# Pre-norm GATv2 graph attention block with residual and GELU feed-forward

A Trainium2 kernel in Tile, and a series of changes to it. Each change is traced through the code, then its result is given.

The kernel first finds, for each 128-node tile, the range of 512-edge chunks whose destinations can fall in it, and forms the mean edge attribute for the self loops. A node pass on ScalarE, VectorE, GpSimd and TensorE writes the layer-normed projections to `xl_dram`, `xr_sb` and the self-loop scores in `self_sb`. The main loop visits the 98 node tiles and runs a software pipeline over each tile's chunks: gathers and loads, scores on TensorE, then a running-maximum softmax that rescales `acc` and adds `s_ps`. In that loop the matmul outputs live in two PSUM pools, `ps2` with two buffers per tag and `ps1` with one, and dependencies tracked on the tiles order the engines. A last pass normalises `h_sb`, applies the GELU feed-forward and stores the sum with the residuals.

## The reference

~~~python
import numpy as np
import jax
import jax.numpy as jnp
def _softmax(x, axis=-1):
    return jax.nn.softmax(x, axis=axis)
def _gelu(x):
    return jax.nn.gelu(x, approximate=True)
def _silu(x):
    return jax.nn.silu(x)
def _sigmoid(x):
    return jax.nn.sigmoid(x)
def _layernorm(x, axis=-1, eps=1e-05):
    m = jnp.mean(x, axis=axis, keepdims=True)
    v = jnp.var(x, axis=axis, keepdims=True)
    return (x - m) / jnp.sqrt(v + eps)
def _scatter_add(tgt, idx, src, axis=0):
    return tgt.at[idx].add(src)
def _segment_sum(src, seg, n):
    return jax.ops.segment_sum(src, seg, n)
kernel_name = 'mk_gnn_preln_d1_gnn_r8_4f5d5f'
def setup_inputs(seed: int=0):
    np.random.seed(seed)
    _w = jnp.asarray
    def _rec_inputs():
        import jax
        import jax.numpy as jnp
        _gk = jax.random.key(seed)
        x = -0.000202 + 1 * jax.random.normal(jax.random.fold_in(_gk, 1), (12500, 128), jnp.float32)
        src = jax.random.randint(jax.random.fold_in(_gk, 2), (400000,), 0, 12500, jnp.int32)
        dst = jax.random.randint(jax.random.fold_in(_gk, 3), (400000,), 0, 12500, jnp.int32)
        _o = jnp.argsort(dst, stable=True)
        src = src[_o]
        dst = dst[_o]
        edge_attr_32 = 0.000298249 + 1.00014 * jax.random.normal(jax.random.fold_in(_gk, 11), (400000, 32), jnp.float32)
        return (x, src, dst, edge_attr_32)
    x, src, dst, edge_attr_32 = _rec_inputs()
    def _L0_gnn_setup():
        import jax, jax.numpy as jnp
        import numpy as np
        N = 6250
        E = 78125
        D = 128
        H = 8
        C = D // H
        DE = 32
        NEG_SLOPE = 0.2
        LN_EPS = 1e-05
        def _ln(x, g, b):
            mu = x.mean(-1, keepdims=True)
            var = ((x - mu) ** 2).mean(-1, keepdims=True)
            return (x - mu) * jax.lax.rsqrt(var + LN_EPS) * g + b
        def _gatv2(x, edge_index, edge_attr, W_l, W_r, W_e, att, bias):
            n = x.shape[0]
            loop = jnp.arange(n, dtype=edge_index.dtype)
            src = jnp.concatenate([edge_index[0], loop])
            dst = jnp.concatenate([edge_index[1], loop])
            ea = jnp.concatenate([edge_attr, jnp.broadcast_to(edge_attr.mean(0), (n, edge_attr.shape[1]))], 0)
            x_l = (x @ W_l).reshape(n, H, C)
            x_r = (x @ W_r).reshape(n, H, C)
            e = (ea @ W_e).reshape(-1, H, C)
            m = jax.nn.leaky_relu(x_l[src] + x_r[dst] + e, NEG_SLOPE)
            alpha = jnp.einsum('ehc,hc->eh', m, att)
            amax = jax.ops.segment_max(alpha, dst, num_segments=n)
            expa = jnp.exp(alpha - amax[dst])
            denom = jax.ops.segment_sum(expa, dst, num_segments=n)
            a = expa / (denom[dst] + 1e-16)
            out = jax.ops.segment_sum(x_l[src] * a[:, :, None], dst, num_segments=n)
            return out.reshape(n, D) + bias
        key = jax.random.key(seed)
        k = jax.random.split(key, 9)
        def gw(i, shape, fan_in):
            return jax.random.normal(k[i], shape, jnp.float32) / np.sqrt(fan_in).astype(np.float32)
        return {'x': jax.random.normal(k[0], (N, D), jnp.float32), 'edge_index': jax.random.randint(k[1], (2, E), 0, N, jnp.int32), 'edge_attr': jax.random.normal(k[2], (E, DE), jnp.float32), 'W_l': gw(3, (D, D), D), 'W_r': gw(4, (D, D), D), 'W_e': gw(5, (DE, D), DE), 'att': gw(6, (H, C), C), 'bias': jnp.zeros((D,), jnp.float32), 'ln1_g': jnp.ones((D,), jnp.float32), 'ln1_b': jnp.zeros((D,), jnp.float32), 'ln2_g': jnp.ones((D,), jnp.float32), 'ln2_b': jnp.zeros((D,), jnp.float32), 'W1': gw(7, (D, 2 * D), D), 'b1': jnp.zeros((2 * D,), jnp.float32), 'W2': gw(8, (2 * D, D), 2 * D), 'b2': jnp.zeros((D,), jnp.float32)}
    _L0_gnn_all = _L0_gnn_setup()
    _L0_gnn_in = {k: v for k, v in _L0_gnn_all.items() if k in ('W_l', 'W_r', 'W_e', 'att', 'bias', 'ln1_g', 'ln1_b', 'ln2_g', 'ln2_b', 'W1', 'b1', 'W2', 'b2')}
    del _L0_gnn_all
    return {'x': x, 'src': src, 'dst': dst, 'edge_attr_32': edge_attr_32, 'L0_gnn_W_l': _L0_gnn_in['W_l'], 'L0_gnn_W_r': _L0_gnn_in['W_r'], 'L0_gnn_W_e': _L0_gnn_in['W_e'], 'L0_gnn_att': _L0_gnn_in['att'], 'L0_gnn_bias': _L0_gnn_in['bias'], 'L0_gnn_ln1_g': _L0_gnn_in['ln1_g'], 'L0_gnn_ln1_b': _L0_gnn_in['ln1_b'], 'L0_gnn_ln2_g': _L0_gnn_in['ln2_g'], 'L0_gnn_ln2_b': _L0_gnn_in['ln2_b'], 'L0_gnn_W1': _L0_gnn_in['W1'], 'L0_gnn_b1': _L0_gnn_in['b1'], 'L0_gnn_W2': _L0_gnn_in['W2'], 'L0_gnn_b2': _L0_gnn_in['b2']}
def reference(x, src, dst, edge_attr_32, L0_gnn_W_l, L0_gnn_W_r, L0_gnn_W_e, L0_gnn_att, L0_gnn_bias, L0_gnn_ln1_g, L0_gnn_ln1_b, L0_gnn_ln2_g, L0_gnn_ln2_b, L0_gnn_W1, L0_gnn_b1, L0_gnn_W2, L0_gnn_b2):
    import jax
    import jax.numpy as jnp
    def _L0_gnn_ref(x, edge_index, edge_attr, W_l, W_r, W_e, att, bias, ln1_g, ln1_b, ln2_g, ln2_b, W1, b1, W2, b2):
        import jax, jax.numpy as jnp
        import numpy as np
        N = 6250
        E = 78125
        D = 128
        H = 8
        C = D // H
        DE = 32
        NEG_SLOPE = 0.2
        LN_EPS = 1e-05
        def _ln(x, g, b):
            mu = x.mean(-1, keepdims=True)
            var = ((x - mu) ** 2).mean(-1, keepdims=True)
            return (x - mu) * jax.lax.rsqrt(var + LN_EPS) * g + b
        def _gatv2(x, edge_index, edge_attr, W_l, W_r, W_e, att, bias):
            n = x.shape[0]
            loop = jnp.arange(n, dtype=edge_index.dtype)
            src = jnp.concatenate([edge_index[0], loop])
            dst = jnp.concatenate([edge_index[1], loop])
            ea = jnp.concatenate([edge_attr, jnp.broadcast_to(edge_attr.mean(0), (n, edge_attr.shape[1]))], 0)
            x_l = (x @ W_l).reshape(n, H, C)
            x_r = (x @ W_r).reshape(n, H, C)
            e = (ea @ W_e).reshape(-1, H, C)
            m = jax.nn.leaky_relu(x_l[src] + x_r[dst] + e, NEG_SLOPE)
            alpha = jnp.einsum('ehc,hc->eh', m, att)
            amax = jax.ops.segment_max(alpha, dst, num_segments=n)
            expa = jnp.exp(alpha - amax[dst])
            denom = jax.ops.segment_sum(expa, dst, num_segments=n)
            a = expa / (denom[dst] + 1e-16)
            out = jax.ops.segment_sum(x_l[src] * a[:, :, None], dst, num_segments=n)
            return out.reshape(n, D) + bias
        h = x + _gatv2(_ln(x, ln1_g, ln1_b), edge_index, edge_attr, W_l, W_r, W_e, att, bias)
        ff = jax.nn.gelu(_ln(h, ln2_g, ln2_b) @ W1 + b1, approximate=False) @ W2 + b2
        return h + ff
    edge_index = jnp.stack([src, dst])
    h = jnp.maximum(_layernorm(x, axis=-1), 0.0)
    x = x + _L0_gnn_ref(h, edge_index, edge_attr_32, L0_gnn_W_l, L0_gnn_W_r, L0_gnn_W_e, L0_gnn_att, L0_gnn_bias, L0_gnn_ln1_g, L0_gnn_ln1_b, L0_gnn_ln2_g, L0_gnn_ln2_b, L0_gnn_W1, L0_gnn_b1, L0_gnn_W2, L0_gnn_b2)
    return x
~~~

## The kernel

This version passes the check below.

~~~python
from contextlib import ExitStack
import numpy as np
import concourse.bacc as bacc
import concourse.bass as bass
import concourse.tile as tile
from concourse import mybir
from concourse._compat import with_exitstack
from concourse.bass import ds
from concourse.bass_utils import run_bass_kernel_spmd
from concourse.masks import make_identity
F32 = mybir.dt.float32
BF16 = mybir.dt.bfloat16
I32 = mybir.dt.int32
AF = mybir.ActivationFunctionType
OP = mybir.AluOpType
AX = mybir.AxisListType
PSUM = bass.MemoryType.PSUM
P = 128
H = 8
C = P // H
DE = 32
K = 4
CE = K * P
GT = 7
LO = 32
SLOPE = 0.2
EPS = 1e-5
FAR = 1e30
NO_NODE = 1 << 20
def row_bcast(ap, n):
    return bass.AP(tensor=ap.tensor, offset=ap.offset, ap=[[0, P], [1, n]])
def column(ap):
    return bass.AP(tensor=ap.tensor, offset=ap.offset, ap=[[1, P], [1, 1]])
def norm_scale(nc, pool, stats, n):
    rstd = pool.tile([P, n], F32, name="rstd")
    nc.vector.tensor_scalar(rstd, stats[:, :, 1], EPS, None, op0=OP.add)
    nc.scalar.activation(rstd, rstd, AF.Sqrt)
    nc.vector.reciprocal(rstd, rstd)
    nmr = pool.tile([P, n], F32, name="nmr")
    nc.vector.scalar_tensor_tensor(nmr, stats[:, :, 0], -1.0, rstd, op0=OP.mult, op1=OP.mult)
    return rstd, nmr
def node_stats(nc, pool, x, n):
    stats = pool.tile([P, n, 2], F32, name="stats")
    for t in range(n):
        s6 = pool.tile([P, 6], F32, name="s6")
        nc.vector.bn_stats(s6, x[:, t, :])
        nc.vector.bn_aggr(stats[:, t, :], s6)
    return stats
@with_exitstack
def tile_gnn(
    ctx: ExitStack,
    tc: tile.TileContext,
    n_edges: int,
    x,
    src,
    dst,
    dst_tiles,
    ea_t,
    w_l,
    w_r,
    w_e,
    att,
    bias,
    ln1_g,
    ln1_b,
    ln2_g,
    ln2_b,
    w1,
    b1,
    w2,
    b2,
    out,
):
    nc = tc.nc
    NT = x.shape[0] // P
    NCH = dst.shape[0] // CE
    NG = NT // GT
    CPP = 7
    CP = NCH // CPP
    x_t = x.rearrange("(t p) f -> p t f", p=P)
    out_t = out.rearrange("(t p) f -> p t f", p=P)
    const = ctx.enter_context(tc.tile_pool(name="const", bufs=1))
    keep = ctx.enter_context(tc.tile_pool(name="keep", bufs=1))
    dram = ctx.enter_context(tc.tile_pool(name="dram", bufs=1, space=bass.MemoryType.DRAM))
    xl_dram = dram.tile([NT * P, P], F32, name="xl_dram")
    xl_t = xl_dram.rearrange("(t p) f -> p t f", p=P)
    h_sb = keep.tile([P, NT, P], F32, name="h_sb")
    xr_sb = keep.tile([P, NT, P], F32, name="xr_sb")
    self_sb = keep.tile([P, NT, H], F32, name="self_sb")
    src_sb = keep.tile([P, NCH * K], I32, name="src_sb")
    dst_sb = keep.tile([P, NCH * K], F32, name="dst_sb")
    range_sb = keep.tile([1, 2, NT], I32, name="range_sb")
    ident = const.tile([P, P], F32, name="ident")
    make_identity(nc, ident)
    wlr = const.tile([P, 2, P], F32, name="wlr")
    nc.scalar.dma_start(wlr[:, 0, :], w_l)
    nc.scalar.dma_start(wlr[:, 1, :], w_r)
    we4 = const.tile([P, P], F32, name="we4")
    for q in range(P // DE):
        nc.scalar.dma_start(we4[q * DE : (q + 1) * DE, :], w_e)
    w1_sb = const.tile([P, 2 * P], F32, name="w1_sb")
    nc.scalar.dma_start(w1_sb, w1)
    w2_sb = const.tile([P, 2, P], F32, name="w2_sb")
    nc.scalar.dma_start(w2_sb, w2.rearrange("(k p) f -> p k f", p=P))
    cols = const.tile([P, 7], F32, name="cols")
    for i, v in enumerate((ln1_g, ln1_b, ln2_g, ln2_b, att, b1[0:P], b1[P : 2 * P])):
        nc.scalar.dma_start(cols[:, i : i + 1], column(v))
    g1_c, b1n_c, g2_c, b2n_c, att_c = (cols[:, i : i + 1] for i in range(5))
    att_r = const.tile([P, P], F32, name="att_r")
    nc.scalar.dma_start(att_r, row_bcast(att, P))
    bias_r = const.tile([P, P], F32, name="bias_r")
    nc.scalar.dma_start(bias_r, row_bcast(bias, P))
    b2_r = const.tile([P, P], F32, name="b2_r")
    nc.scalar.dma_start(b2_r, row_bcast(b2, P))
    iota_n = const.tile([P, P], F32, name="iota_n")
    nc.gpsimd.iota(iota_n, pattern=[[1, P]], base=0, channel_multiplier=0, allow_small_or_imprecise_dtypes=True)
    iota_p = const.tile([P, 1], F32, name="iota_p")
    nc.gpsimd.iota(iota_p, pattern=[[0, 1]], base=0, channel_multiplier=1, allow_small_or_imprecise_dtypes=True)
    node0 = const.tile([P, NT], F32, name="node0")
    nc.gpsimd.iota(node0, pattern=[[P, NT]], base=0, channel_multiplier=0, allow_small_or_imprecise_dtypes=True)
    attbd = const.tile([P, LO + H], F32, name="attbd")
    pick = const.tile([LO + H, H, P], BF16, name="pick")
    with tc.tile_pool(name="build", bufs=1) as build:
        fh = build.tile([P, H], F32, name="fh")
        nc.gpsimd.iota(fh, pattern=[[-C, H]], base=0, channel_multiplier=1, allow_small_or_imprecise_dtypes=True)
        below = build.tile([P, H], F32, name="below")
        nc.vector.tensor_scalar(below, fh, float(C), None, op0=OP.is_lt)
        nc.vector.scalar_tensor_tensor(fh, fh, 0.0, below, op0=OP.is_ge, op1=OP.mult)
        nc.vector.memset(attbd, 0.0)
        nc.vector.tensor_scalar(attbd[:, 0:H], fh, att_c, None, op0=OP.mult)
        nc.vector.tensor_scalar(attbd[:, LO : LO + H], fh, att_c, None, op0=OP.mult)
        kh = build.tile([LO + H, H, P], F32, name="kh")
        nc.gpsimd.iota(
            kh, pattern=[[-1, H], [0, P]], base=0, channel_multiplier=1, allow_small_or_imprecise_dtypes=True
        )
        high = build.tile([LO + H, H, P], F32, name="high")
        nc.vector.tensor_scalar(high, kh, 0.0, None, op0=OP.is_equal)
        nc.vector.scalar_tensor_tensor(pick, kh, float(LO), high, op0=OP.is_equal, op1=OP.add)
    nc.sync.dma_start(src_sb, src)
    with tc.tile_pool(name="rng", bufs=1) as rng, tc.tile_pool(name="rng_ps", bufs=1, space=PSUM) as rng_ps:
        di = rng.tile([P, NCH * K], I32, name="di")
        nc.sync.dma_start(di, dst_tiles)
        nc.vector.tensor_copy(dst_sb, di)
        dc = rng.tile([CP, CPP, CE], I32, name="dc")
        nc.sync.dma_start(dc, dst.rearrange("(p k e) -> p k e", k=CPP, e=CE))
        low = rng.tile([CP, CPP], F32, name="low")
        nc.vector.tensor_reduce(low, dc, AX.X, OP.min)
        top = rng.tile([CP, CPP], F32, name="top")
        nc.vector.tensor_reduce(top, dc, AX.X, OP.max)
        after = rng.tile([CP, CPP], F32, name="after")
        nc.gpsimd.iota(after, pattern=[[1, CPP]], base=1, channel_multiplier=CPP, allow_small_or_imprecise_dtypes=True)
        before = rng.tile([CP, CPP], F32, name="before")
        nc.vector.tensor_scalar(before, after, -1.0, float(NCH + 1), op0=OP.mult, op1=OP.add)
        node1 = rng.tile([CP, NT], F32, name="node1")
        nc.vector.tensor_scalar(node1, node0[:CP], float(P), None, op0=OP.add)
        ends = rng.tile([CP, 2, NT], F32, name="ends")
        nc.vector.memset(ends, 0.0)
        for k in range(CPP):
            m = rng.tile([CP, NT], F32, name="m", bufs=2)
            nc.vector.tensor_scalar(m, node1, low[:, k : k + 1], None, op0=OP.is_gt)
            nc.vector.scalar_tensor_tensor(m, node0[:CP], top[:, k : k + 1], m, op0=OP.is_le, op1=OP.mult)
            for i, v in enumerate((before, after)):
                nc.vector.scalar_tensor_tensor(
                    ends[:, i, :], m, v[:, k : k + 1], ends[:, i, :], op0=OP.mult, op1=OP.max
                )
        ends_row = rng.tile([1, 2, NT], F32, name="ends_row")
        for i in range(2):
            ps = rng_ps.tile([NT, CP], F32, name="ps")
            nc.tensor.transpose(ps, ends[:, i, :], ident[:CP, :CP])
            best = rng.tile([NT, 1], F32, name="best", bufs=2)
            nc.vector.tensor_reduce(best, ps, AX.X, OP.max)
            row = rng_ps.tile([1, NT], F32, name="row")
            nc.tensor.transpose(row, best, ident[:NT, :NT])
            nc.vector.tensor_copy(ends_row[:, i, :], row)
        first = rng.tile([1, NT], F32, name="first")
        nc.vector.tensor_scalar(first, ends_row[:, 0, :], -1.0, float(NCH), op0=OP.mult, op1=OP.add)
        num = rng.tile([1, NT], F32, name="num")
        nc.vector.tensor_sub(num, ends_row[:, 1, :], first)
        nc.vector.tensor_scalar(range_sb[:, 1, :], num, 0.0, None, op0=OP.max)
        nc.vector.tensor_scalar(range_sb[:, 0, :], first, float(NCH - 1), None, op0=OP.min)
    el_r = const.tile([P, P], F32, name="el_r")
    Q = P // DE
    EQ = NCH * CE // Q
    NL = next(n for n in range(1, EQ + 1) if EQ % n == 0 and EQ // n <= 3584)
    W = EQ // NL
    with tc.tile_pool(name="mean", bufs=3) as mean, tc.tile_pool(name="mean1", bufs=1) as mean1, tc.tile_pool(
        name="mean_ps", bufs=1, space=PSUM
    ) as mean_ps:
        part = mean1.tile([P, NL], F32, name="part")
        for i in range(NL):
            t = mean.tile([P, W], F32, name="t")
            for q in range(Q):
                nc.sync.dma_start(t[q * DE : (q + 1) * DE, :], ea_t[:, q * EQ + i * W : q * EQ + (i + 1) * W])
            nc.vector.tensor_reduce(part[:, i : i + 1], t, AX.X, OP.add)
        tot = mean1.tile([P, 1], F32, name="tot")
        nc.vector.tensor_reduce(tot, part, AX.X, OP.add)
        nc.vector.tensor_scalar(tot, tot, 1.0 / n_edges, None, op0=OP.mult)
        tot_b = mean1.tile([P, P], F32, name="tot_b")
        nc.vector.tensor_copy(tot_b, tot.to_broadcast([P, P]))
        el_ps = mean_ps.tile([P, P], F32, name="el_ps")
        nc.tensor.matmul(el_ps, tot_b, we4, start=True, stop=True)
        nc.vector.tensor_copy(el_r, el_ps)
    with tc.tile_pool(name="node", bufs=2) as node, tc.tile_pool(name="node_ps", bufs=2, space=PSUM) as node_ps:
        for g in range(NG):
            ts = slice(g * GT, (g + 1) * GT)
            xg = node.tile([P, GT, P], F32, name="xg")
            nc.scalar.dma_start(xg, x_t[:, ts, :])
            rstd, nmr = norm_scale(nc, node, node_stats(nc, node, xg, GT), GT)
            hg = h_sb[:, ts, :]
            for t in range(GT):
                nc.scalar.activation(
                    hg[:, t, :], xg[:, t, :], AF.Relu, bias=nmr[:, t : t + 1], scale=rstd[:, t : t + 1]
                )
            rstd, nmr = norm_scale(nc, node, node_stats(nc, node, hg, GT), GT)
            xlg = node.tile([P, GT, P], F32, name="xlg")
            for t in range(GT):
                hn = node.tile([P, P], F32, name="hn")
                nc.scalar.activation(
                    hn, hg[:, t, :], AF.Identity, bias=nmr[:, t : t + 1], scale=rstd[:, t : t + 1]
                )
                tp = node_ps.tile([P, P], F32, name="tp")
                nc.tensor.transpose(tp, hn, ident)
                hT = node.tile([P, P], F32, name="hT")
                nc.vector.tensor_scalar(hT, tp, g1_c, b1n_c, op0=OP.mult, op1=OP.add)
                lr = node_ps.tile([P, 2, P], F32, name="lr")
                nc.tensor.matmul(lr, hT, wlr, start=True, stop=True)
                nc.scalar.copy(xlg[:, t, :], lr[:, 0, :])
                nc.vector.tensor_copy(xr_sb[:, g * GT + t, :], lr[:, 1, :])
            nc.sync.dma_start(xl_t[:, ts, :], xlg)
            z = node.tile([P, GT, P], F32, name="z")
            nc.gpsimd.tensor_add(z, xlg, xr_sb[:, ts, :])
            nc.gpsimd.tensor_add(z, z, el_r[:, None, :].to_broadcast([P, GT, P]))
            nc.vector.scalar_tensor_tensor(z, z, SLOPE, z, op0=OP.mult, op1=OP.max)
            nc.vector.tensor_mul(z, z, att_r[:, None, :].to_broadcast([P, GT, P]))
            nc.vector.tensor_reduce(
                self_sb[:, ts, :].rearrange("p t h -> p (t h)"),
                z.rearrange("p t (h c) -> p (t h) c", c=C),
                AX.X,
                OP.add,
            )
    with ExitStack() as es:
        once = es.enter_context(tc.tile_pool(name="once", bufs=1))
        pipe_pool = es.enter_context(tc.tile_pool(name="pipe", bufs=1))
        work = es.enter_context(tc.tile_pool(name="work", bufs=2))
        ps2 = es.enter_context(tc.tile_pool(name="ps2", bufs=2, space=PSUM))
        ps1 = es.enter_context(tc.tile_pool(name="ps1", bufs=1, space=PSUM))
        base = once.tile([P, 1], F32, name="base")
        nid = once.tile([P, 1], F32, name="nid")
        xr_n = once.tile([P, P], F32, name="xr_n")
        xl_n = once.tile([P, P], F32, name="xl_n")
        top_n = once.tile([P, H], F32, name="top_n")
        acc = once.tile([P, H, C + 1], F32, name="acc")
        with tc.For_i(0, NT) as t:
            first = nc.values_load(range_sb[0:1, 0, ds(t, 1)], min_val=0, max_val=NCH - 1)
            num = nc.values_load(range_sb[0:1, 1, ds(t, 1)], min_val=0, max_val=NCH)
            nc.sync.dma_start(xl_n, xl_t[:, ds(t, 1), :].rearrange("p t f -> p (t f)"))
            nc.vector.tensor_copy(base, node0[:, ds(t, 1)])
            nc.vector.tensor_add(nid, iota_p, base)
            nc.scalar.copy(xr_n, xr_sb[:, ds(t, 1), :].rearrange("p t f -> p (t f)"))
            nc.vector.tensor_copy(top_n, self_sb[:, ds(t, 1), :].rearrange("p t h -> p (t h)"))
            nc.vector.memset(acc, 1.0)
            nc.vector.tensor_copy(acc[:, :, 0:C], xl_n.rearrange("p (h c) -> p h c", c=C))
            def load(pipe, i):
                c = nc.s_assert_within(
                    first + i, 0, NCH - 1, skip_runtime_bounds_check_because="first + num is at most NCH"
                )
                idx = work.tile([P, K], I32, name="idx")
                nc.gpsimd.tensor_copy(idx, src_sb[:, ds(c * K, K)])
                xs = pipe.intermediate_tile([P, K * P], F32, name="xs")
                for j in range(K):
                    nc.gpsimd.indirect_dma_start(
                        out=xs[:, j * P : (j + 1) * P],
                        out_offset=None,
                        in_=xl_dram,
                        in_offset=bass.IndirectOffsetOnAxis(ap=idx[:, j : j + 1], axis=0),
                    )
                db = pipe.intermediate_tile([P, CE], I32, name="db")
                nc.sync.dma_start(db, dst[ds(c * CE, CE)].partition_broadcast(P))
                ea = pipe.intermediate_tile([DE, CE], F32, name="ea")
                nc.sync.dma_start(ea, ea_t[:, ds(c * CE, CE)])
                d = pipe.intermediate_tile([P, K], F32, name="d")
                nc.vector.tensor_scalar(d, dst_sb[:, ds(c * K, K)], base, None, op0=OP.subtract)
                return xs, db, ea, d
            def score(pipe, i, loaded):
                xs, db, ea, d = loaded
                ne = pipe.intermediate_tile([P, CE], F32, name="ne")
                nc.vector.tensor_scalar(ne, db, nid, None, op0=OP.is_equal)
                far = work.tile([P, CE], F32, name="far")
                nc.scalar.activation(far, ne, AF.Copy, bias=-FAR, scale=FAR)
                en = pipe.intermediate_tile([P, K, P], F32, name="en")
                nc.vector.tensor_tensor(
                    en,
                    iota_n[:, None, :].to_broadcast([P, K, P]),
                    d[:, :, None].to_broadcast([P, K, P]),
                    op=OP.is_equal,
                )
                out_d = work.tile([P, K], F32, name="out_d")
                nc.vector.tensor_scalar(out_d, d, 0.0, None, op0=OP.is_lt)
                nc.vector.scalar_tensor_tensor(out_d, d, float(P), out_d, op0=OP.is_ge, op1=OP.add)
                z = ps2.tile([P, CE], F32, name="z")
                nc.tensor.matmul(z, xr_n, ne, start=True, stop=False)
                nc.tensor.matmul(z, we4[0:DE, :], ea, start=False, stop=False)
                for j in range(K):
                    js = slice(j * P, (j + 1) * P)
                    nc.tensor.matmul(z[:, js], xs[:, js], ident, start=False, stop=(j == K - 1))
                zs = work.tile([P, CE], F32, name="zs")
                nc.scalar.activation(zs, z, AF.Copy, scale=SLOPE)
                m = work.tile([P, CE], F32, name="m")
                nc.vector.tensor_tensor(m, z, zs, op=OP.max)
                al_ps = ps1.tile([P, K, H], F32, name="al_ps")
                for j in range(K):
                    nc.tensor.matmul(
                        al_ps[:, j, :], m[:, j * P : (j + 1) * P], attbd[:, 0:H], start=True, stop=True
                    )
                al = pipe.intermediate_tile([P, K, H], F32, name="al")
                nc.vector.scalar_tensor_tensor(
                    al, out_d[:, :, None].to_broadcast([P, K, H]), -FAR, al_ps, op0=OP.mult, op1=OP.add
                )
                at_ps = ps2.tile([LO + H, CE], F32, name="at_ps")
                nc.tensor.matmul(at_ps, attbd, m, start=True, stop=True)
                at = work.tile([LO + H, CE], BF16, name="at")
                nc.scalar.copy(at, at_ps)
                nc.vector.tensor_sub(at[LO:], at_ps[LO:], at[LO:])
                mx = pipe.intermediate_tile([P, H], F32, name="mx")
                for h in range(H):
                    ab = ps2.tile([P, CE], F32, name="ab")
                    nc.tensor.matmul(ab, pick[:, h, :], at, start=True, stop=True)
                    junk = work.tile([P, CE], BF16, name="junk")
                    nc.vector.tensor_tensor_reduce(
                        junk, ab, far, 1.0, -FAR, op0=OP.add, op1=OP.max, accum_out=mx[:, h : h + 1]
                    )
                xk = pipe.intermediate_tile([P, K * P], F32, name="xk")
                nc.scalar.copy(xk, xs)
                return xk, ne, en, al, mx
            def collect(pipe, i, scored):
                xs, ne, en, al, mx = scored
                new = work.tile([P, H], F32, name="new")
                nc.vector.tensor_max(new, top_n, mx)
                old = work.tile([P, H], F32, name="old")
                nc.vector.tensor_sub(old, top_n, new)
                nc.scalar.activation(old, old, AF.Exp)
                nc.vector.tensor_copy(top_n, new)
                mx_ps = ps1.tile([P, K, H], F32, name="mx_ps", tag="al_ps")
                for j in range(K):
                    nc.tensor.matmul(mx_ps[:, j, :], ne[:, j * P : (j + 1) * P], new, start=True, stop=True)
                w = work.tile([P, K, H], F32, name="w")
                nc.vector.tensor_sub(w, al, mx_ps)
                v = work.tile([P, K * H, C + 1], F32, name="v")
                nc.scalar.activation(v[:, :, C], w.rearrange("p k h -> p (k h)"), AF.Exp)
                nc.vector.tensor_mul(
                    v[:, :, 0:C],
                    xs.rearrange("p (kh c) -> p kh c", c=C),
                    v[:, :, C : C + 1].to_broadcast([P, K * H, C]),
                )
                s_ps = ps1.tile([P, H, C + 1], F32, name="s_ps")
                for j in range(K):
                    nc.tensor.matmul(
                        s_ps, en[:, j, :], v[:, j * H : (j + 1) * H, :], start=(j == 0), stop=(j == K - 1)
                    )
                nc.vector.tensor_mul(acc, acc, old[:, :, None].to_broadcast([P, H, C + 1]))
                nc.vector.tensor_add(acc, acc, s_ps)
            tc.For_i_pipelined([load, score, collect], 0, num, pool=pipe_pool, unroll=4)
            den = once.tile([P, H], F32, name="den")
            nc.vector.tensor_scalar(den, acc[:, :, C], 1e-16, None, op0=OP.add)
            nc.vector.reciprocal(den, den)
            o = once.tile([P, P], F32, name="o")
            nc.vector.tensor_mul(
                o.rearrange("p (h c) -> p h c", c=C), acc[:, :, 0:C], den[:, :, None].to_broadcast([P, H, C])
            )
            nc.vector.tensor_add(o, o, bias_r)
            h_n = h_sb[:, ds(t, 1), :].rearrange("p t f -> p (t f)")
            nc.vector.tensor_add(h_n, h_n, o)
    with tc.tile_pool(name="ff", bufs=2) as ff, tc.tile_pool(name="ff_ps", bufs=2, space=PSUM) as ff_ps:
        rstds = ff.tile([P, NT], F32, name="rstds", bufs=1)
        nmrs = ff.tile([P, NT], F32, name="nmrs", bufs=1)
        for g in range(NG):
            ts = slice(g * GT, (g + 1) * GT)
            rstd, nmr = norm_scale(nc, ff, node_stats(nc, ff, h_sb[:, ts, :], GT), GT)
            nc.vector.tensor_copy(rstds[:, ts], rstd)
            nc.vector.tensor_copy(nmrs[:, ts], nmr)
        for t0 in range(0, NT, K):
            n = min(K, NT - t0)
            ts = slice(t0, t0 + n)
            xg = ff.tile([P, K, P], F32, name="xg")
            nc.sync.dma_start(xg[:, :n, :], x_t[:, ts, :])
            nc.gpsimd.tensor_add(xg[:, :n, :], xg[:, :n, :], h_sb[:, ts, :])
            nc.gpsimd.tensor_add(xg[:, :n, :], xg[:, :n, :], b2_r[:, None, :].to_broadcast([P, n, P]))
            tp = ff_ps.tile([P, K, P], F32, name="tp")
            for i in range(n):
                hn = ff.tile([P, P], F32, name="hn")
                nc.scalar.activation(
                    hn,
                    h_sb[:, t0 + i, :],
                    AF.Identity,
                    bias=nmrs[:, t0 + i : t0 + i + 1],
                    scale=rstds[:, t0 + i : t0 + i + 1],
                )
                nc.tensor.transpose(tp[:, i, :], hn, ident)
            hT = ff.tile([P, K, P], F32, name="hT")
            nc.vector.tensor_scalar(hT[:, :n, :], tp[:, :n, :], g2_c, b2n_c, op0=OP.mult, op1=OP.add)
            gel = ff.tile([P, 2, K, P], F32, name="gel")
            for k in range(2):
                u_ps = ff_ps.tile([P, K, P], F32, name="u_ps")
                nc.tensor.matmul(
                    u_ps[:, :n, :], w1_sb[:, k * P : (k + 1) * P], hT[:, :n, :], start=True, stop=True
                )
                nc.scalar.activation(gel[:, k, :n, :], u_ps[:, :n, :], AF.Gelu, bias=cols[:, 5 + k : 6 + k])
            y_ps = ff_ps.tile([P, K, P], F32, name="y_ps")
            for i in range(n):
                for k in range(2):
                    nc.tensor.matmul(
                        y_ps[:, i, :], gel[:, k, i, :], w2_sb[:, k, :], start=(k == 0), stop=(k == 1)
                    )
            y = ff.tile([P, K, P], F32, name="y")
            nc.vector.tensor_add(y[:, :n, :], xg[:, :n, :], y_ps[:, :n, :])
            nc.scalar.dma_start(out_t[:, ts, :], y[:, :n, :])
def kernel(
    x,
    src,
    dst,
    edge_attr_32,
    L0_gnn_W_l,
    L0_gnn_W_r,
    L0_gnn_W_e,
    L0_gnn_att,
    L0_gnn_bias,
    L0_gnn_ln1_g,
    L0_gnn_ln1_b,
    L0_gnn_ln2_g,
    L0_gnn_ln2_b,
    L0_gnn_W1,
    L0_gnn_b1,
    L0_gnn_W2,
    L0_gnn_b2,
):
    x, src, dst, ea = (np.asarray(a) for a in (x, src, dst, edge_attr_32))
    n_nodes, n_edges = x.shape[0], src.shape[0]
    n_pad = -(-n_nodes // (P * GT)) * P * GT
    e_pad = -(-n_edges // (CE * 7)) * CE * 7
    x_in = np.zeros((n_pad, P), x.dtype)
    x_in[:n_nodes] = x
    src_in = np.zeros(e_pad, src.dtype)
    src_in[:n_edges] = src
    dst_in = np.full(e_pad, NO_NODE, dst.dtype)
    dst_in[:n_edges] = dst
    ea_in = np.zeros((DE, e_pad), ea.dtype)
    ea_in[:, :n_edges] = ea.T
    ins = {
        "x": x_in,
        "src": np.ascontiguousarray(src_in.reshape(-1, P).T),
        "dst": dst_in,
        "dst_tiles": np.ascontiguousarray(dst_in.reshape(-1, P).T),
        "ea_t": ea_in,
        "w_l": L0_gnn_W_l,
        "w_r": L0_gnn_W_r,
        "w_e": L0_gnn_W_e,
        "att": np.asarray(L0_gnn_att).reshape(-1),
        "bias": L0_gnn_bias,
        "ln1_g": L0_gnn_ln1_g,
        "ln1_b": L0_gnn_ln1_b,
        "ln2_g": L0_gnn_ln2_g,
        "ln2_b": L0_gnn_ln2_b,
        "w1": L0_gnn_W1,
        "b1": L0_gnn_b1,
        "w2": L0_gnn_W2,
        "b2": L0_gnn_b2,
    }
    nc = bacc.Bacc("TRN2", target_bir_lowering=False, num_devices=1)
    arrays, args = {}, {}
    for name, a in ins.items():
        a = np.ascontiguousarray(a)
        arrays[f"in_{name}"] = a
        args[name] = nc.dram_tensor(f"in_{name}", a.shape, mybir.dt.from_np(a.dtype), kind="ExternalInput").ap()
    out = nc.dram_tensor("out", (n_pad, P), F32, kind="ExternalOutput").ap()
    with tile.TileContext(nc) as tc:
        tile_gnn(tc, n_edges, out=out, **args)
    r = run_bass_kernel_spmd(nc, [arrays], core_ids=[0])
    return r.results[0]["out"][:n_nodes]
~~~

## The check

Each version is built for the chip and then run in the instruction-level simulator with its race detector on. The run must end, and the outputs must be finite and agree with the reference within bounds. A version can fail by a data race (a PSUM bank conflict among them), a semaphore race, a deadlock, NaN or inf, wrong values, a read of memory that it has not written, or a refusal by the build. The simulator fills memory that was never written with NaN and refuses most reads of bytes that still belong to an earlier tile. Tile gives a tile its slot at its first write; tiles of one tag take their slots in the order in which the code first writes them, while other ready work may be reordered; a deadlock over slots is found when the kernel is built.

## Change 1, to the kernel above

~~~diff
--- before.py
+++ after.py
@@ -340,7 +340,7 @@
                 nc.vector.tensor_sub(old, top_n, new)
                 nc.scalar.activation(old, old, AF.Exp)
                 nc.vector.tensor_copy(top_n, new)
-                mx_ps = ps1.tile([P, K, H], F32, name="mx_ps", tag="al_ps")
+                mx_ps = ps1.tile([P, K, H], F32, name="mx_ps")
                 for j in range(K):
                     nc.tensor.matmul(mx_ps[:, j, :], ne[:, j * P : (j + 1) * P], new, start=True, stop=True)
                 w = work.tile([P, K, H], F32, name="w")
~~~

The tag "al_ps" is removed from mx_ps in collect, so mx_ps takes a slot of its own in ps1 instead of sharing that of al_ps. Two things are to be checked: whether the slots of ps2 and ps1 together fit in the eight PSUM banks, and whether each read of al_ps and mx_ps sees only the values its own matmuls wrote.

`ps2` is opened with `bufs=2` and holds three tags: `z`, `at_ps` and `ab`. Each row is `CE` = 512 fp32 values, 2048 bytes, so three tags times two buffers take six banks. `ps1` has `bufs=1`. With `name="mx_ps"` and no tag it now holds three tags: `al_ps` (128 bytes a row), `mx_ps` (128) and `s_ps` (8 × 17 × 4 = 544). A PSUM tile is padded to a whole bank, so small rows save nothing, and `ps1` takes three.

The pools `rng_ps`, `mean_ps` and `node_ps` have left their `with` blocks, and `ff_ps` opens later, so only these two count. The Trainium skill's page "PSUM — Partial Sum Buffer" gives eight banks per partition. Six and three are nine, and `ps1`, opened second, does not fit.

On the other point, of these two PSUM tiles `al` reads `al_ps` and `w` reads `mx_ps`, and each read follows its own tile's four `start=True` matmuls. The values would be right, but allocation of `ps1` fails while the kernel is built.

Verdict: the build refuses it.

Result: the version was refused by the build.

~~~text
ValueError: Not enough space for pool "ps1" with 6 kb per partition, max_allocated=0 in MemoryType.PSUM. There was 2 banks left
  Pool allocated at kernel.py:246
  line 476, in kernel: tile_gnn(tc, n_edges, out=out, **args)
~~~

## Change 2, to the kernel above

~~~diff
--- before.py
+++ after.py
@@ -281,13 +281,13 @@
                 d = pipe.intermediate_tile([P, K], F32, name="d")
                 nc.vector.tensor_scalar(d, dst_sb[:, ds(c * K, K)], base, None, op0=OP.subtract)
                 return xs, db, ea, d
-            def score(pipe, i, loaded):
+            def compute(pipe, i, loaded):
                 xs, db, ea, d = loaded
-                ne = pipe.intermediate_tile([P, CE], F32, name="ne")
+                ne = work.tile([P, CE], F32, name="ne")
                 nc.vector.tensor_scalar(ne, db, nid, None, op0=OP.is_equal)
                 far = work.tile([P, CE], F32, name="far")
-                nc.scalar.activation(far, ne, AF.Copy, bias=-FAR, scale=FAR)
-                en = pipe.intermediate_tile([P, K, P], F32, name="en")
+                nc.vector.tensor_scalar(far, db, nid, -FAR, op0=OP.not_equal, op1=OP.mult)
+                en = work.tile([P, K, P], F32, name="en")
                 nc.vector.tensor_tensor(
                     en,
                     iota_n[:, None, :].to_broadcast([P, K, P]),
@@ -312,16 +312,16 @@
                     nc.tensor.matmul(
                         al_ps[:, j, :], m[:, j * P : (j + 1) * P], attbd[:, 0:H], start=True, stop=True
                     )
-                al = pipe.intermediate_tile([P, K, H], F32, name="al")
+                al = work.tile([P, K, H], F32, name="al")
                 nc.vector.scalar_tensor_tensor(
                     al, out_d[:, :, None].to_broadcast([P, K, H]), -FAR, al_ps, op0=OP.mult, op1=OP.add
                 )
-                at_ps = ps2.tile([LO + H, CE], F32, name="at_ps")
+                at_ps = ps1.tile([LO + H, CE], F32, name="at_ps")
                 nc.tensor.matmul(at_ps, attbd, m, start=True, stop=True)
                 at = work.tile([LO + H, CE], BF16, name="at")
                 nc.scalar.copy(at, at_ps)
                 nc.vector.tensor_sub(at[LO:], at_ps[LO:], at[LO:])
-                mx = pipe.intermediate_tile([P, H], F32, name="mx")
+                mx = work.tile([P, H], F32, name="mx")
                 for h in range(H):
                     ab = ps2.tile([P, CE], F32, name="ab")
                     nc.tensor.matmul(ab, pick[:, h, :], at, start=True, stop=True)
@@ -329,18 +329,13 @@
                     nc.vector.tensor_tensor_reduce(
                         junk, ab, far, 1.0, -FAR, op0=OP.add, op1=OP.max, accum_out=mx[:, h : h + 1]
                     )
-                xk = pipe.intermediate_tile([P, K * P], F32, name="xk")
-                nc.scalar.copy(xk, xs)
-                return xk, ne, en, al, mx
-            def collect(pipe, i, scored):
-                xs, ne, en, al, mx = scored
                 new = work.tile([P, H], F32, name="new")
                 nc.vector.tensor_max(new, top_n, mx)
                 old = work.tile([P, H], F32, name="old")
                 nc.vector.tensor_sub(old, top_n, new)
                 nc.scalar.activation(old, old, AF.Exp)
                 nc.vector.tensor_copy(top_n, new)
-                mx_ps = ps1.tile([P, K, H], F32, name="mx_ps", tag="al_ps")
+                mx_ps = ps1.tile([P, K, H], F32, name="mx_ps")
                 for j in range(K):
                     nc.tensor.matmul(mx_ps[:, j, :], ne[:, j * P : (j + 1) * P], new, start=True, stop=True)
                 w = work.tile([P, K, H], F32, name="w")
@@ -359,7 +354,7 @@
                     )
                 nc.vector.tensor_mul(acc, acc, old[:, :, None].to_broadcast([P, H, C + 1]))
                 nc.vector.tensor_add(acc, acc, s_ps)
-            tc.For_i_pipelined([load, score, collect], 0, num, pool=pipe_pool, unroll=4)
+            tc.For_i_pipelined([load, compute], 0, num, pool=pipe_pool, unroll=2)
             den = once.tile([P, H], F32, name="den")
             nc.vector.tensor_scalar(den, acc[:, :, C], 1e-16, None, op0=OP.add)
             nc.vector.reciprocal(den, den)
~~~

Score and collect become one stage, compute, with work tiles in place of intermediate tiles, far computed from db, at_ps moved to ps1, an untagged mx_ps and unroll=2. Two things are to be checked: whether the slots of ps2 and ps1 fit in eight PSUM banks, and whether far is 0 where db equals nid and -FAR elsewhere.

`ps2` now holds two tags, `z` and `ab`, each 512 fp32 values wide, or one 2 KiB bank; two buffers each make four banks. `ps1` holds `al_ps`, `at_ps`, `mx_ps` and `s_ps`, one padded bank each, so four more. The sum is eight, the number the Trainium skill's page "PSUM — Partial Sum Buffer" gives per partition. The single slots can be reused every chunk: all readers of each tile, such as `nc.scalar.copy(at, at_ps)` and the `tensor_sub` after it, stand in the same call of `compute`.

In `far`, `not_equal` yields 0 where `db` equals `nid` and 1 elsewhere, and the multiplication by `-FAR` gives -0 or -1e30. Adding -0 leaves `ab` unchanged. Node ids and the padding id `1 << 20` stay below 2^24, so the fp32 comparison is exact.

Merging the stages keeps the running maximum in order: `new` and `old` read `top_n` before `nc.vector.tensor_copy(top_n, new)` writes it. `xs` is now read directly by the product that fills `v`, inside the stage that receives it.

Verdict: it passes the check.

Result: the version passed the check.

## Change 3, on top of change 2

~~~diff
--- before.py
+++ after.py
@@ -316,7 +316,7 @@
                 nc.vector.scalar_tensor_tensor(
                     al, out_d[:, :, None].to_broadcast([P, K, H]), -FAR, al_ps, op0=OP.mult, op1=OP.add
                 )
-                at_ps = ps1.tile([LO + H, CE], F32, name="at_ps")
+                at_ps = ps2.tile([LO + H, CE], F32, name="at_ps")
                 nc.tensor.matmul(at_ps, attbd, m, start=True, stop=True)
                 at = work.tile([LO + H, CE], BF16, name="at")
                 nc.scalar.copy(at, at_ps)
~~~

The tile at_ps is taken from ps2, which has two buffers per tag, instead of from ps1, which has one. Two things are to be checked: whether both reads of at_ps that form at are done before its slot is written again, and whether the slots of ps2 and ps1 together fit in the eight PSUM banks.

`at_ps` is written by one matmul and read twice in the same call of `compute`: by `nc.scalar.copy(at, at_ps)` and by `nc.vector.tensor_sub(at[LO:], at_ps[LO:], at[LO:])`. Its slot is released only after every accessor, and the dependencies on the tile hold a later matmul into that slot back until both reads are done. The reads are safe with one buffer or two.

`ps2` has `bufs=2`, and with `at_ps` it holds three tags: `z`, `at_ps` and `ab`. Each row is 512 fp32 values, 2048 bytes, one bank. `at_ps` spans only `LO + H` = 40 partitions, but its row still fills a bank. Three tags times two buffers make six banks.

`ps1` still holds `al_ps`, `mx_ps` and `s_ps`, since `mx_ps` carries no shared tag in the version it starts from. Their rows are 128, 128 and 544 bytes, each padded to a bank, so `ps1` takes three. Six plus three is nine against eight banks, and the build cannot place `ps1`.

Verdict: the build refuses it.

Result: the version was refused by the build.

~~~text
ValueError: Not enough space for pool "ps1" with 6 kb per partition, max_allocated=0 in MemoryType.PSUM. There was 2 banks left
  Pool allocated at kernel.py:246
  line 471, in kernel: tile_gnn(tc, n_edges, out=out, **args)
~~~

## Change 4, on top of change 2

~~~diff
--- before.py
+++ after.py
@@ -313,9 +313,7 @@
                         al_ps[:, j, :], m[:, j * P : (j + 1) * P], attbd[:, 0:H], start=True, stop=True
                     )
                 al = work.tile([P, K, H], F32, name="al")
-                nc.vector.scalar_tensor_tensor(
-                    al, out_d[:, :, None].to_broadcast([P, K, H]), -FAR, al_ps, op0=OP.mult, op1=OP.add
-                )
+                nc.vector.tensor_add(al, al_ps, out_d[:, :, None].to_broadcast([P, K, H]))
                 at_ps = ps1.tile([LO + H, CE], F32, name="at_ps")
                 nc.tensor.matmul(at_ps, attbd, m, start=True, stop=True)
                 at = work.tile([LO + H, CE], BF16, name="at")
~~~

The instruction that forms al now adds out_d to al_ps directly, without first multiplying out_d by -FAR. Two things are to be checked: whether the Exp of w stays finite for edges whose destination lies outside the node tile, and whether en is zero for those edges so that their rows of v add nothing to s_ps.

For an edge outside the tile, `out_d` is 1: one of `is_lt` 0 and `is_ge` `float(P)` holds, never both. No partition's `nid` equals its destination, so its column of `ne` is zero and `mx_ps`, a product of that column with the finite `new`, is 0. Then `w` is the edge's `al_ps` plus 1. That score sums 16 terms of `attbd` times a leaky value of a projected, layer-normed row plus a projected edge attribute. The weights are divided by the square root of their fan-in, so scores are of order one, far below the 88 or so where fp32 Exp overflows. Padding edges use row 0 and zero attributes, and stay finite too.

`en` compares `iota_n`, 0 to 127, with `d`. A `d` outside that range matches nothing, so the edge's 128 entries are 0. The `s_ps` matmul multiplies finite `v` by 0, in the numerator columns and in column `C`.

Edges inside have `out_d` 0, so `al` equals `al_ps`. The running maximum uses `far`, which is unchanged.

Verdict: it passes the check.

Result: the version passed the check.
